# Graph network node block: edge aggregation, layer norm, two-layer MLP, residual

A Trainium2 kernel in raw Bass, and a series of changes to it. Each change is traced through the code, then its result is given.

The kernel processes nodes in 15 batches of two to four 128-row tiles, and each batch draws its edge lists from one or two groups. The Pool queue gathers node rows into `xr` and edge rows into `ell` and scatters results. The Scalar queue applies masks and activations and forms most high parts of split operands. The Vector queue reduces edge lists by trees, computes layer-norm moments and most low parts, and adds the residual, while the Tensor queue transposes `cat` and runs `layer1` and `layer2` over 120 chunks. Small rings of buffers, indexed by batch, group or chunk, carry data between the queues, and counted semaphores such as `hi_done`, `lo_done`, `masked` and `tree_done` order every handover.

## The inputs

The reference program's inputs, by name, type and shape:

~~~text
x: float32 [6250, 256]
src: int32 [106250]
dst: int32 [106250]
edge_attr_96: float32 [106250, 96]
L0_gnn_u: float32 [8, 64]
L0_gnn_W1: float32 [608, 1024]
L0_gnn_b1: float32 [1024]
L0_gnn_W2: float32 [1024, 256]
L0_gnn_b2: float32 [256]
~~~

## The kernel

This version passes the check below. Parts that the changes do not touch are left out, as marked.

~~~python
import itertools
import concourse.bass as bass
from concourse import mybir
P = 128
def gnn_block(nc, x, dst, edge, u, W1, b1, W2, b2, out):
    f32, f32r, i32, bf16 = mybir.dt.float32, mybir.dt.float32r, mybir.dt.int32, mybir.dt.bfloat16
    ALU, ACT, AX = mybir.AluOpType, mybir.ActivationFunctionType, mybir.AxisListType
    N, D = x.shape
    NE, F = edge.shape
    G = u.shape[1]
    H = W1.shape[1]
    HC = H // P
    K = D + 3 * F
    assert K + G == W1.shape[0]
    KC = K // P
    KR = K - KC * P
    CAT = KC * P + 3 * KR
    FMAX = 3.3895e38
    EPS = 1e-5
    PER = -(-N // P)
    TWICE = PER * P - N
    LOW = [2, 2, 5, 5, 8, 8, 9, 9, 10, 10, 10, 10, 10, 10, 11, 11, 12, 12, 12, 12, 13, 13, 13, 13, 14, 14, 14, 14, 15, 15, 15, 15,
           15, 15, 15, 15, 16, 16, 16, 16, 17, 17, 17, 17, 18, 18, 18, 18, 20]
    CAP = [15, 15, 15, 15, 16, 16, 17, 17, 17, 17, 17, 17, 18, 18, 19, 19, 19, 19, 19, 19, 20, 20, 20, 20, 21, 21, 21, 21, 22, 22,
           22, 22, 23, 23, 24, 24, 24, 24, 25, 25, 27, 27, 28, 28, 29, 31, 32, 35, 40]
    assert len(LOW) == len(CAP) == PER
    BATCHES = [[(4, 5)], [(6, 7)], [(8, 9), (44,)], [(10, 11), (45,)], [(12, 13), (46,)], [(14, 15), (47,)], [(16, 17), (48,)],
               [(18, 19), (42, 43)], [(20, 21), (40, 41)], [(22, 23), (38, 39)], [(24, 25), (36, 37)], [(26, 27), (34, 35)],
               [(28, 29), (32, 33)], [(0, 1), (2, 3)], [(30, 31)]]
    NB = len(BATCHES)
    NCH = NB * HC
# ... lines 32 to 43 left out
    assert sorted(tiles) == list(range(PER)) and len(tiles) == PER
    NG = len(groups)
    assert all(len(gs) <= 2 for gs in BATCHES)
    ELL, ES = 56, 26
    assert all(n * (k1 + k2) <= ELL and n * k2 <= ES for _, n, k1, k2, _, _ in groups)
    MASKED = 4
    assert all(k2 <= k1 or a < MASKED for a, _, k1, k2, _, _ in groups)
    KM = max(k2 for _, _, _, k2, _, _ in groups)
    XS = 4
    WARM = 26
    def width(b):
        return len(t_of[b])
    def before_in_slot(b, k):
        older = [c for c in range(b) if width(c) > k]
        return t_of[older[-1]][k] if older else None
    SC = 850
    SR = NE // SC
    STEP = 50
    SPR = SC // STEP
    NS = NE // STEP
    assert SR * SC == NE and SR <= P and SPR * STEP == SC and NS * STEP == NE
    WIN = 21 * STEP
    MEAN = NE // N
    def part(q):
        w = 160 if q <= 8 else 232 if q <= 24 else 304
        return max(0, MEAN * q + STEP // 2 - w // 2), w
    assert max(sum(part(q)) for q in range(PER + 1)) <= WIN
    ON_ACT = list(range(1, 45, 2))
    ON_DVE = [q for q in range(PER + 1) if q not in ON_ACT]
    ROW = 250
    NROW = NE // ROW
    assert NROW * ROW == NE
    def sbuf(name, shape, dt=f32):
        return nc.alloc_sbuf_tensor(name, shape, dt)
# ... lines 78 to 91 left out
    SLOT = (ELL + ES) * F
# ... lines 93 to 141 left out
    def psum(name, shape):
        return nc.alloc_psum_tensor(name, shape, f32)
# ... lines 144 to 146 left out
    S = nc.alloc_semaphore
# ... lines 148 to 168 left out
    dstp = nc.dram_tensor("dstp", [NS + WIN // STEP, STEP], i32, kind="Internal").ap()
    gsum = nc.dram_tensor("gsum", [N, F], f32, kind="Internal").ap()
    gmax = nc.dram_tensor("gmax", [N, F], f32, kind="Internal").ap()
    gcnt = nc.dram_tensor("gcnt", [N, 1], f32, kind="Internal").ap()
    dst_row = dst.rearrange("(r c) -> r c", c=ROW)
    dst_sd = dst.rearrange("(r c) -> r c", c=SC)
    XUSES = [[b for b in range(NB) if b % XS == i] for i in range(XS)]
    def xs_count(b):
        return 16 * sum(width(c) for c in range(b + 1) if c % XS == b % XS)
    def ell_count(g):
        return 32 * sum(groups[c][1] for c in range(g + 1) if c % 2 == g % 2)
    def evac_count(b, bank=1):
        return sum((width(c) + 1) // 2 for c in range(b)) + min(bank + 1, (width(b) + 1) // 2)
    def ybank(b, j):
        return yps[b % 2 * 2 + j // 2]
    def ks(j):
        return slice(j * P, (j + 1) * P)
    EARLY = 8
    assert max(BATCHES[0][0] + BATCHES[1][0]) < EARLY and min(BATCHES[0][0] + BATCHES[1][0]) >= MASKED
    assert width(0) == width(1) == 2 and len(groups) > 2 and g_of[1] == [1]
    def trans_at(b, k):
        return HC - 1 if b == 1 else (2, 3, 5, 6)[k]
    def trans_bank(b, k):
        return yps[2 + b] if b < 2 and k == 1 else tps
    with nc.Block() as block:
        @block.sync
        def _(sp):
            sp.dma_start(sd[0:SR, 0:SC], dst_sd).then_inc(sd_in, 16)
            sp.wait_ge(seam_free, 2)
            sp.dma_start(dstp[0:NS, :], dst.rearrange("(r c) -> r c", c=STEP)).then_inc(dstp_in, 16)
            sp.dma_start(dstp[NS:NS + WIN // STEP, :], tail[:, :]).then_inc(dstp_in, 16)
# ... lines 200 to 203 left out
            for r in range(3):
                sp.dma_start(raw1r[r * KR:(r + 1) * KR, :], W1[KC * P:K, :]).then_inc(w1r_in, 16)
            sp.dma_start(raw2, W2.rearrange("(c p) d -> p c d", p=P)).then_inc(w2_in, 16)
            sp.dma_start(w1u, W1[K:K + G, :]).then_inc(c_in, 16)
            sp.dma_start(u0[:, :], u[0:1, :].rearrange("a g -> g a"), allow_slow_non_contiguous=True).then_inc(c_in, 16)
            sp.dma_start(b1c[:, :], b1.rearrange("(c p) -> p c", p=P), allow_slow_non_contiguous=True).then_inc(c_in, 16)
            sp.dma_start(b2b[:, :], b2.rearrange("(a d) -> a d", a=1).broadcast_to([P, D])).then_inc(c_in, 16)
            sp.wait_ge(flag_ready, 1)
            general = sp.value_load(flag[0:1, 0:1], min_val=0, max_val=1)
# ... lines 213 to 224 left out
        def _(pool):
# ... lines 226 to 250 left out
            pool.wait_ge(w1a_in, 16)
            pool.tensor_copy(w1h[:, 0:2, :], raw1[0]).then_inc(w_pool, 1)
            pool.wait_ge(w_pool, 1)
            pool.tensor_tensor(out=w1l[:, 0:2, :], in0=raw1[0], in1=w1h[:, 0:2, :], op=ALU.subtract).then_inc(w_pool, 1)
            def gather_x(b, ks_):
                if b >= XS and ks_[0] == 0:
                    pool.wait_ge(stored[b % XS], xs_count(b - XS))
                for k in ks_:
                    i = tiles[t_of[b][k]]
                    pool.indirect_dma_start(out=xr[:, b % XS, k, :], out_offset=None, in_=x,
                                            in_offset=bass.IndirectOffsetOnAxis(ap=nid[:, i:i + 1], axis=0)).then_inc(x_in[b % XS], 16)
            def gather_edges(g, idx, lo, kk):
                a, n, k1, k2, _, _ = groups[g]
                for j in range(n):
                    at = (j * (k1 + k2) + lo) * F
                    pool.indirect_dma_start(out=ell[g % 2][:, at:at + kk * F], out_offset=None, in_=edge,
                                            in_offset=bass.IndirectOffsetOnAxis(ap=idx[:, a + j:a + j + 1], axis=0)).then_inc(ell_in[g % 2], 16)
            def gather_group(g):
                _, _, k1, k2, _, _ = groups[g]
                if g >= 2:
                    pool.wait_ge(tree_done, g - 1)
                gather_edges(g, idx1, 0, k1)
                gather_edges(g, idx2, k1, k2)
            def scatter(b):
                for k, t in enumerate(t_of[b]):
                    i = tiles[t]
                    pool.wait_ge(evac_done, evac_count(b, k // 2))
                    pool.indirect_dma_start(out=out, out_offset=bass.IndirectOffsetOnAxis(ap=oidx[:, i:i + 1], axis=0),
                                            in_=xr[:, b % XS, k, :], in_offset=None,
                                            bounds_check=N - 1, oob_is_err=False).then_inc(stored[b % XS], 16)
            pool.wait_ge(idx_ready, 1)
            gather_x(0, [0])
            pool.wait_ge(idx_ready, 2)
            gather_edges(0, idx1, 0, groups[0][2])
            pool.wait_ge(idx_ready, 3)
            gather_edges(0, idx2, groups[0][2], groups[0][3])
            gather_x(0, list(range(1, width(0))))
            pool.wait_ge(flag_ready, 1)
            general = pool.value_load(flag[0:1, 0:1], min_val=0, max_val=1)
            def gather_general(g):
                a, n, _, _, _, _ = groups[g]
                with pool.If(general > 0):
                    pool.wait_ge(g_out, 48)
                    pool.wait_ge(gt_used, g)
                    for j in range(n):
                        for lo, size, rows in ((0, F, gsum), (F, F, gmax), (2 * F, 1, gcnt)):
                            pool.indirect_dma_start(out=gst[:, j, lo:lo + size], out_offset=None, in_=rows,
                                                    in_offset=bass.IndirectOffsetOnAxis(ap=nid[:, a + j:a + j + 1], axis=0)).then_inc(gt_in, 16)
            gather_general(0)
            pool.wait_ge(w_pool, 2)
            gather_group(1)
            for s in range(-1, NB + 1):
                if s + 2 < NB:
                    if s == 0:
                        pool.wait_ge(w_lo, 3)
                    gather_x(s + 2, list(range(width(s + 2))))
                for i, g in enumerate(g_of[s + 1] if s + 1 < NB else []):
                    if g + 1 < NG:
                        gather_general(g + 1)
                    if g == 0:
                        pool.wait_ge(idx_ready, 6)
                        pool.wait_ge(w_lo, 1)
                    if g + 2 < NG:
                        gather_group(g + 2)
# ... lines 315 to 321 left out
        def _(act):
            act.wait_ge(consts, 2)
            act.activation(warm[:, 0:1], pid[:, :], ACT.Sign)
            act.wait_ge(thr_ready, 1)
            act.wait_ge(win_in, 16)
            for i, q in enumerate(ON_ACT):
                lo, w = part(q)
                act.wait_ge(act_counts, max(i - 1, 0))
                act.activation(junka[i % 2][:, 0:w], dw[:, lo:lo + w], ACT.Sign, bias=thrh[:, q:q + 1], scale=-1.0,
                               accum_out=cnt[:, q:q + 1]).then_inc(act_counts, 1)
            act.wait_ge(w1b_in, 16)
            act.activation(w1h[:, 2:4, :], raw1[1], ACT.Copy).then_inc(w_hi, 1)
            act.wait_ge(w1r_in, 48)
            act.activation(w1r[:, :], raw1r[0:3 * KR, :], ACT.Copy).then_inc(w_hi, 1)
            act.wait_ge(w2_in, 16)
            act.activation(w2h[:, :, :], raw2, ACT.Copy).then_inc(w_hi, 1)
            act.activation(warm[:, 1:2], pid[:, :], ACT.Sqrt)
            def root(b):
                n = width(b)
                act.wait_ge(var_ready, b + 1)
                act.activation(sd_[:, b % 2, 0:n], ve[:, b % 2, 0:n], ACT.Sqrt).then_inc(std_ready, 1)
            def mask(g, piece=0, pieces=1):
                a, n, k1, k2, _, _ = groups[g]
                if g == 0:
                    act.wait_ge(mask_ready, 1)
                if g == 1 and piece == 0:
                    act.wait_ge(bias_ps, 1)
                if g == 2:
                    act.wait_ge(mask_ready, 2)
                if piece == 0:
                    act.wait_ge(ell_in[g % 2], ell_count(g))
                for at in range(n * k2 * piece // pieces, n * k2 * (piece + 1) // pieces):
                    j, e = at // k2, at % k2
                    src = (j * (k1 + k2) + k1 + e) * F
                    last = act.activation(es[g % 2][:, at * F:(at + 1) * F], ell[g % 2][:, src:src + F], ACT.Copy, scale=mk[:, a + j, e:e + 1])
                if piece == pieces - 1 or g == 0:
                    last.then_inc(masked, 1)
            def relu(C):
                cols = width(C // HC) * P
                m = C % HC
                act.wait_ge(l1_done, C + 1)
                act.wait_ge(lo_done, max(C - 1, 0))
                act.activation(hf[C % 2][:, 0:cols], l1ps[C % 2][:, 0:cols], ACT.Relu, bias=b1e[:, m:m + 1])
                act.wait_ge(l2_done, max(C - 2, 0))
                act.activation(hh[C % 3][:, 0:cols], l1ps[C % 2][:, 0:cols], ACT.Relu, bias=b1e[:, m:m + 1]).then_inc(hi_done, 1)
            def norm(b, k):
                old = before_in_slot(b, k)
                if k == 0:
                    act.wait_ge(ln_done, b + 1)
                    if b:
                        act.wait_ge(xb_done, b)
                if old is not None:
                    act.wait_ge(trans_done, old + 1)
                act.activation(cat[:, k, 0:D], xr[:, b % XS, k, :], ACT.Relu, bias=off[:, b % 2, k:k + 1], scale=rs[:, b % 2, k:k + 1]).then_inc(h_done, 1)
            def means(g):
                a, n, _, _, k, t = groups[g]
                act.wait_ge(tree_done, g + 1)
                for j in range(n):
                    c, sc = cat[:, k + j, :], rc[:, a + j:a + j + 1]
                    act.activation(c[:, D + 2 * F:KC * P], c[:, D:D + F - KR], ACT.Copy, scale=sc)
                    act.activation(c[:, KC * P:CAT].rearrange("p (r k) -> p r k", k=KR), c[:, None, D + F - KR:D + F].broadcast_to([P, 3, KR]),
                                   ACT.Copy, scale=sc).then_inc(outs_done, 1)
            def in_hi(b, k):
                act.wait_ge(trans_done, t_of[b][k] + 1)
                if k == 0 and b >= 2:
                    act.wait_ge(l1_done, (b - 1) * HC)
                act.activation(inh[b % 2][:, :, ks(k)], trans_bank(b, k)[:, :].rearrange("p (c n) -> p c n", n=P), ACT.Copy).then_inc(hiT_done, 1)
            def rem_in_hi(b):
                n = width(b)
                act.wait_ge(trans_done, t_of[b][-1] + 1)
                act.activation(inr[b % 2][:, 0:n * P], tpr[0:3 * KR, 0:n * P], ACT.Copy).then_inc(rem_hi, 1)
            def groups_in(b):
                return g_of[b] if b < NB else []
            def in_high(b, k):
                if b < NB and k < width(b):
                    in_hi(b, k)
                    if k == width(b) - 1:
                        rem_in_hi(b)
            mask(0, 0, 2)
            root(0)
            norm(0, 0)
            norm(0, 1)
            means(0)
            in_high(0, 0)
            in_high(0, 1)
            mask(1, 0, 2)
            act.wait_ge(bias_set, 1)
            relu(0)
# ... lines 410 to 417 left out
            relu(5)
            mask(2, 0, 2)
            means(1)
            relu(6)
            relu(7)
            in_high(1, 0)
            in_high(1, 1)
            mask(2, 1, 2)
            root(2)
            mask(3, 0, 2)
            for s in range(1, NB):
                b = s + 1
                n, gs, ahead = width(b) if b < NB else 0, groups_in(b), groups_in(b + 1)
                for m in range(HC):
                    if m == 1:
                        for k in range(min(n, 1)):
                            norm(b, k)
                    if m == 2:
                        for k in range(1, min(n, 2)):
                            norm(b, k)
                        if n:
                            means(gs[0])
                    if m == 3:
                        in_high(b, 0)
                        for k in range(2, n):
                            norm(b, k)
                    if m == 4:
                        in_high(b, 1)
                    if m == 5 and len(gs) > 1:
                        means(gs[1])
                    if m == 6:
                        in_high(b, 2)
                    if m == 7:
                        in_high(b, 3)
                    relu(s * HC + m)
                    if m == 0 and len(gs) > 1:
                        mask(gs[1], 1, 2)
                    if m == 6 and ahead:
                        root(b + 1)
                    if 4 <= m < 7 and ahead:
                        mask(ahead[0], m - 4, 3)
                    if m == 7 and len(ahead) > 1:
                        mask(ahead[1], 0, 2)
        @block.tensor
        def _(pe):
# ... lines 463 to 473 left out
            def transposes(b, k):
# ... lines 475 to 479 left out
                if t >= 2 or trans_bank(b, k) is tps and t:
                    pe.wait_ge(loT_done, t if trans_bank(b, k) is tps else t_of[b][0])
                for c in range(KC):
                    pe.transpose(trans_bank(b, k)[:, ks(c)], cat[:, k, ks(c)], ident[:, :])
                if k == 0 and b:
                    pe.wait_ge(rem_lo, b)
                pe.transpose(tpr[0:3 * KR, ks(k)], cat[:, k, KC * P:CAT], ident[:, :]).then_inc(trans_done, 1)
            def layer1(C):
                b, m = C // HC, C % HC
                cols = width(b) * P
                if m == 0:
                    pe.wait_ge(hiT_done, t_of[b][-1] + 1)
                if C >= 2:
                    pe.wait_ge(hi_done, C - 1)
                ps = l1ps[C % 2][:, 0:cols]
                for wt in (w1h, w1l):
                    if C == 0 and wt is w1l:
                        pe.wait_ge(w_pool, 2)
                    for c in range(KC):
                        if C == 0 and wt is w1l and c == 2:
                            pe.wait_ge(w_lo, 1)
                        pe.matmul(ps, wt[:, c, ks(m)], inh[b % 2][:, c, 0:cols], start=(c == 0 and wt is w1h), stop=False)
                if m == 0:
                    pe.wait_ge(loT_done, t_of[b][-1] + 1)
                for c in range(KC):
                    pe.matmul(ps, w1h[:, c, ks(m)], inl[b % 2][:, c, 0:cols], start=False, stop=False)
                if m == 0:
                    pe.wait_ge(rem_lo, b + 1)
                if C == 0:
                    pe.wait_ge(w_lo, 2)
                pe.matmul(ps, w1r[:, ks(m)], inr[b % 2][:, 0:cols], start=False, stop=True).then_inc(l1_done, 1)
            def layer2(C):
                b, m = C // HC, C % HC
                n = width(b)
                if m == 0:
                    if b >= 2:
                        pe.wait_ge(evac_done, evac_count(b - 2))
                pe.wait_ge(hi_done, C + 1)
                for j in range(n):
                    for wt in (w2h, w2l):
                        pe.matmul(ybank(b, j)[:, j % 2 * D:(j % 2 + 1) * D], hh[C % 3][:, ks(j)], wt[:, m, :],
                                  start=(m == 0 and j % 2 == 0 and wt is w2h), stop=False, skip_group_check=True)
                pe.wait_ge(lo_done, C + 1)
                for j in range(n):
                    last = pe.matmul(ybank(b, j)[:, j % 2 * D:(j % 2 + 1) * D], hl[C % 3][:, ks(j)], w2h[:, m, :],
                                     start=False, stop=(m == HC - 1), skip_group_check=True)
                last.then_inc(l2_done, 1)
            pe.wait_ge(w_pool, 1)
            pe.wait_ge(warm_up, 1)
            for _ in range(WARM):
                pe.matmul(yps[3][:, 0:2 * P], w1h[:, 0, 0:P], w1h[:, 1, 0:2 * P], start=True, stop=True)
            transposes(0, 0)
            transposes(0, 1)
            for C in range(NCH):
                s, m = C // HC, C % HC
                if C == 0:
                    pe.wait_ge(w_hi, 2)
                if C == 2:
                    pe.wait_ge(w_hi, 3)
                    pe.wait_ge(w_lo, 3)
                if C == HC:
                    layer2(C - 2)
                layer1(C)
                if C >= 2 and C != HC:
                    layer2(C - 2)
                for k in range(width(s + 1) if s + 1 < NB else 0):
                    if trans_at(s + 1, k) == m:
                        transposes(s + 1, k)
            for C in range(NCH - 2, NCH):
                layer2(C)
        @block.vector
        def _(dve):
            V = dve
# ... lines 553 to 556 left out
            V.tensor_tensor(out=gcmp, in0=brow[:, None, :].broadcast_to([SR, SPR, P]),
                            in1=sd[0:SR, 0:SC].rearrange("p (r c) -> p r c", c=STEP)[:, :, 0:1].broadcast_to([SR, SPR, P]), op=ALU.is_gt).then_inc(coarse, 1)
            dve.wait_ge(consts, 2)
            V.tensor_scalar(out=lim[:, :], in0=pid[:, :], scalar1=float(P - 1), scalar2=float(TWICE), op0=ALU.is_equal, op1=ALU.mult).then_inc(dve_step, 1)
            dve.wait_ge(dve_step, next(step))
            V.tensor_scalar(out=thr[:, :], in0=thr[:, :], scalar1=lim[:, 0:1], scalar2=None, op0=ALU.subtract).then_inc(dve_step, 1)
            dve.wait_ge(dve_step, next(step))
            V.tensor_scalar(out=thrh[:, :], in0=thr[:, :], scalar1=-0.5, scalar2=None, op0=ALU.add).then_inc(thr_ready, 1)
# ... lines 565 to 572 left out
            V.tensor_scalar(out=lorow[:, :], in0=lorow[:, :], scalar1=0.0, scalar2=None, op0=ALU.max).then_inc(e_step, 1)
            V.tensor_tensor(out=t1[:, :], in0=lowrow[:, :], in1=caprow[:, :], op=ALU.subtract).then_inc(t1_step, 1)
            V.tensor_scalar(out=last1[:, :], in0=lowrow[:, :], scalar1=-1.0, scalar2=float(NE), op0=ALU.mult, op1=ALU.add)
            V.memset(badw[:, 1:4, :], 0.0)
            dve.wait_ge(t1_step, 1)
            dve.wait_ge(e_step, 1)
            V.scalar_tensor_tensor(out=lohalf[:, :], in0=wcrow[:, :], scalar=0.5, in1=lorow[:, :], op0=ALU.mult, op1=ALU.add).then_inc(e_step, 1)
            V.tensor_scalar(out=last2[:, :], in0=t1[:, :], scalar1=float(NE), scalar2=None, op0=ALU.add)
            dve.wait_ge(seam_in, 16)
# ... lines 582 to 585 left out
            for i, q in enumerate(ON_DVE):
                lo, w = part(q)
                dve.wait_ge(dve_counts, max(i - 1, 0))
                V.tensor_scalar(out=junkd[i % 2][:, 0:w], in0=dw[:, lo:lo + w], scalar1=thr[:, q:q + 1], scalar2=0.0, op0=ALU.is_lt, op1=ALU.add,
                                accum_out=cnt[:, q:q + 1]).then_inc(dve_counts, 1)
            dve.wait_ge(dve_counts, len(ON_DVE))
            dve.wait_ge(act_counts, len(ON_ACT))
            odd = slice(ON_ACT[0], ON_ACT[-1] + 1, 2)
# ... lines 594 to 606 left out
            def order(r):
                V.max(out=top[:, r * 8:(r + 1) * 8], in_=key[:, :]).then_inc(dve_step, 1)
                dve.wait_ge(dve_step, next(step))
            def without(r):
                V.match_replace(out=key[:, :], in_to_replace=top[:, r * 8:(r + 1) * 8], in_values=key[:, :], imm_value=-1.0).then_inc(dve_step, 1)
                dve.wait_ge(dve_step, next(step))
# ... lines 613 to 633 left out
            def overlap(i):
                w = i.stop - i.start
                return V.tensor_tensor(out=mk[:, i, :], in0=iotak[:, None, :].broadcast_to([P, w, KM]), in1=t1[:, i, None].broadcast_to([P, w, KM]), op=ALU.is_ge)
# ... lines 637 to 645 left out
            indices(late)
            V.tensor_tensor(out=t1[:, late], in0=t1[:, late], in1=s2[:, late], op=ALU.subtract).then_inc(dve_step, 1)
            V.tensor_tensor(out=ef[:, :], in0=ef[:, :], in1=s2[:, :], op=ALU.subtract)
            V.tensor_scalar(out=rc[:, :], in0=dg[:, :], scalar1=1.0, scalar2=None, op0=ALU.max)
# ... lines 650 to 658 left out
            overlap(slice(0, MASKED)).then_inc(mb_step, 1)
            V.tensor_tensor(out=mb[:, :, :], in0=iotak[:, None, :].broadcast_to([P, MASKED, KM]), in1=ef[:, 0:MASKED, None].broadcast_to([P, MASKED, KM]), op=ALU.is_lt).then_inc(mb_step, 1)
            dve.wait_ge(bad_ps, 1)
            V.tensor_copy(bad[0:1, :], yps[3][0:1, 0:2]).then_inc(dve_step, 1)
# ... lines 663 to 668 left out
            with dve.If(general > 0):
                dve.wait_ge(w_pool, 2)
                V.memset(eT[F:F + 1, :], 1.0).then_inc(g_upd, 1)
                for p, (rows_, first, op) in enumerate(((F + 1, 0.0, ALU.add), (F, -FMAX, ALU.max))):
# ... lines 673 to 682 left out
                        V.drain()
                        V.sem_inc(g_used, 1)
                    V.sem_inc(g_done, 1)
                dve.wait_ge(g_out, 48)
            def slots(buf, n, per, lo, hi):
                return buf[:, 0:n * per * F].rearrange("p (n e) -> p n e", n=n)[:, :, lo * F:hi * F]
            def tree_head(g):
                a, n, k1, k2, _, _ = groups[g]
                e, s = ell[g % 2], es[g % 2]
                dve.wait_ge(masked, g + 1)
                if g == 0:
                    at = (k1 + k2 + k1) * F
                    dve.wait_ge(ell_in[0], ell_count(0))
                    V.tensor_tensor(out=s[:, k2 * F:2 * k2 * F].rearrange("p (e f) -> p e f", f=F), in0=e[:, at:at + k2 * F].rearrange("p (e f) -> p e f", f=F),
                                    in1=mk[:, a + 1, 0:k2, None].broadcast_to([P, k2, F]), op=ALU.mult).then_inc(dve_step, 1)
                    dve.wait_ge(dve_step, next(step))
                for lo in range(0, k1, k2):
                    w = min(k2, k1 - lo)
                    if lo:
                        dve.wait_ge(dve_step, next(step))
                    V.tensor_tensor(out=slots(s, n, k2, 0, w), in0=slots(s, n, k2, 0, w), in1=slots(e, n, k1 + k2, lo, lo + w), op=ALU.add).then_inc(dve_step, 1)
                dve.wait_ge(dve_step, next(step))
                if k2 > k1:
                    for j in range(n):
                        w2 = e[:, (j * (k1 + k2) + k1) * F:(j + 1) * (k1 + k2) * F].rearrange("p (e f) -> p e f", f=F)
                        V.tensor_tensor(out=w2, in0=w2, in1=mb[:, a + j, 0:k2, None].broadcast_to([P, k2, F]), op=ALU.min).then_inc(dve_step, 1)
                        dve.wait_ge(dve_step, next(step))
            def halve(out_, buf, n, per, size, op):
                h = size - size // 2
                return V.tensor_tensor(out=slots(buf, n, per, 0, size // 2) if out_ is None else out_, in0=slots(buf, n, per, 0, size // 2),
                                       in1=slots(buf, n, per, h, size), op=op)
            def tree_mid(g):
                a, n, k1, k2, _, _ = groups[g]
                halve(None, ell[g % 2], n, k1 + k2, k1 + k2, ALU.max)
                halve(None, es[g % 2], n, k2, k2, ALU.add).then_inc(dve_step, 1)
                dve.wait_ge(dve_step, next(step))
            def tree_tail(g):
                a, n, k1, k2, k, t = groups[g]
                b = next(c for c in range(NB) if g in g_of[c])
                mx, sm = k1 + k2 - (k1 + k2) // 2, k2 - k2 // 2
                old = [before_in_slot(b, k + j) for j in range(n)]
                while mx > 1 or sm > 1:
                    if mx == 2 or sm == 2:
                        for o in old:
                            if o is not None:
                                dve.wait_ge(trans_done, o + 1)
                    if sm > 1:
                        last = halve(cat[:, k:k + n, D:D + F] if sm == 2 else None, es[g % 2], n, k2, sm, ALU.add)
                        sm -= sm // 2
                    if mx > 1:
                        last = halve(cat[:, k:k + n, D + F:D + 2 * F] if mx == 2 else None, ell[g % 2], n, k1 + k2, mx, ALU.max)
                        mx -= mx // 2
                    if mx > 1 or sm > 1:
                        last.then_inc(dve_step, 1)
                        dve.wait_ge(dve_step, next(step))
                last.then_inc(tree_done, 1)
                with dve.If(general > 0):
                    dve.wait_ge(outs_done, t + n)
                    dve.wait_ge(gt_in, 48 * (t + n))
                    dve.wait_ge(tree_done, g + 1)
                    V.sem_inc(dve_turn, 1)
                    for j in range(n):
                        c, st = cat[:, k + j, :], gst[:, j, :]
                        V.tensor_copy(c[:, D:D + F], st[:, 0:F])
                        V.tensor_scalar(out=r2[:, 0, 0:1], in0=st[:, 2 * F:2 * F + 1], scalar1=1.0, scalar2=None, op0=ALU.min)
                        V.tensor_scalar(out=r2[:, 0, 1:2], in0=st[:, 2 * F:2 * F + 1], scalar1=1.0, scalar2=None, op0=ALU.max)
                        V.drain()
                        V.reciprocal(r2[:, 0, 2:3], r2[:, 0, 1:2])
                        V.drain()
                        V.tensor_scalar(out=c[:, D + F:D + 2 * F], in0=st[:, F:2 * F], scalar1=r2[:, 0, 0:1], scalar2=None, op0=ALU.mult)
                        V.tensor_scalar(out=c[:, D + 2 * F:KC * P], in0=st[:, 0:F - KR], scalar1=r2[:, 0, 2:3], scalar2=None, op0=ALU.mult)
                        V.tensor_scalar(out=c[:, KC * P:CAT].rearrange("p (r k) -> p r k", k=KR), in0=st[:, None, F - KR:F].broadcast_to([P, 3, KR]),
                                        scalar1=r2[:, 0, 2:3], scalar2=None, op0=ALU.mult)
                        V.drain()
                    V.sem_inc(gt_used, 1)
                V.sem_inc(over_done, 1)
            def moments(b):
                n = width(b)
                dve.wait_ge(x_in[b % XS], xs_count(b))
                for k in range(n):
                    last = V.bn_stats(out=stats[:, k, :], in_=xr[:, b % XS, k, :])
                last.then_inc(dve_step, 1)
                dve.wait_ge(dve_step, next(step))
                for k in range(n):
                    last = V.bn_aggr(out=mv[:, b % 2, k, :], in_=stats[:, k, :])
                last.then_inc(dve_step, 1)
                dve.wait_ge(dve_step, next(step))
                V.tensor_scalar(out=ve[:, b % 2, 0:n], in0=mv[:, b % 2, 0:n, 1], scalar1=EPS, scalar2=None, op0=ALU.add).then_inc(var_ready, 1)
            def scales(b):
                p, n = b % 2, width(b)
                dve.wait_ge(std_ready, b + 1)
                V.reciprocal(r0[:, p, 0:n], sd_[:, p, 0:n]).then_inc(dve_step, 1)
                dve.wait_ge(dve_step, next(step))
                V.tensor_tensor(out=r2[:, p, 0:n], in0=r0[:, p, 0:n], in1=r0[:, p, 0:n], op=ALU.mult).then_inc(dve_step, 1)
                dve.wait_ge(dve_step, next(step))
                V.tensor_tensor(out=r2[:, p, 0:n], in0=r2[:, p, 0:n], in1=ve[:, p, 0:n], op=ALU.mult).then_inc(dve_step, 1)
                dve.wait_ge(dve_step, next(step))
                V.tensor_scalar(out=r2[:, p, 0:n], in0=r2[:, p, 0:n], scalar1=-0.5, scalar2=1.5, op0=ALU.mult, op1=ALU.add).then_inc(dve_step, 1)
                dve.wait_ge(dve_step, next(step))
                V.tensor_tensor(out=rs[:, p, 0:n], in0=r0[:, p, 0:n], in1=r2[:, p, 0:n], op=ALU.mult).then_inc(dve_step, 1)
                dve.wait_ge(dve_step, next(step))
                V.scalar_tensor_tensor(out=off[:, p, 0:n], in0=mv[:, p, 0:n, 0], scalar=-1.0, in1=rs[:, p, 0:n], op0=ALU.mult, op1=ALU.mult).then_inc(ln_done, 1)
            def lo(C):
                cols = width(C // HC) * P
                dve.wait_ge(hi_done, C + 1)
                if C >= 3:
                    dve.wait_ge(l2_done, C - 2)
                V.tensor_tensor(out=hl[C % 3][:, 0:cols], in0=hf[C % 2][:, 0:cols], in1=hh[C % 3][:, 0:cols], op=ALU.subtract).then_inc(lo_done, 1)
            def in_lo(b, k):
                dve.wait_ge(hiT_done, t_of[b][k] + 1)
                V.tensor_tensor(out=inl[b % 2][:, :, ks(k)], in0=trans_bank(b, k)[:, :].rearrange("p (c n) -> p c n", n=P), in1=inh[b % 2][:, :, ks(k)], op=ALU.subtract).then_inc(loT_done, 1)
            def rem_in_lo(b):
                n = width(b)
                dve.wait_ge(rem_hi, b + 1)
                V.tensor_tensor(out=inr[b % 2][2 * KR:3 * KR, 0:n * P], in0=tpr[2 * KR:3 * KR, 0:n * P], in1=inr[b % 2][2 * KR:3 * KR, 0:n * P], op=ALU.subtract).then_inc(rem_lo, 1)
            def residual(b):
                n = width(b)
                dve.wait_ge(h_done, t_of[b][-1] + 1)
                for j in range(0, n, 2):
                    w = min(2, n - j)
                    last = V.tensor_tensor(out=xr[:, b % XS, j:j + w, :], in0=xr[:, b % XS, j:j + w, :], in1=cat[:, j:j + w, 0:D], op=ALU.add)
                last.then_inc(dve_step, 1)
                dve.wait_ge(dve_step, next(step))
                for j in range(0, n, 2):
                    w = min(2, n - j)
                    last = V.tensor_tensor(out=xr[:, b % XS, j:j + w, :], in0=xr[:, b % XS, j:j + w, :], in1=b2b[:, None, :].broadcast_to([P, w, D]), op=ALU.add)
                last.then_inc(xb_done, 1)
            def output(b):
                n = width(b)
                dve.wait_ge(l2_done, (b + 1) * HC)
                dve.wait_ge(xb_done, b + 1)
                for j in range(0, n, 2):
                    w = min(2, n - j)
                    V.tensor_tensor(out=xr[:, b % XS, j:j + w, :], in0=ybank(b, j)[:, 0:w * D].rearrange("p (j d) -> p j d", d=D),
                                    in1=xr[:, b % XS, j:j + w, :], op=ALU.add).then_inc(evac_done, 1)
            def in_low(b, k):
                if b < NB and k < width(b):
                    in_lo(b, k)
                    if k == width(b) - 1:
                        rem_in_lo(b)
            tree_head(0)
            V.sem_inc(warm_up, 1)
            moments(0)
            tree_mid(0)
            scales(0)
            tree_tail(0)
            dve.wait_ge(w_hi, 1)
            V.tensor_tensor(out=w1l[:, 2:4, :], in0=raw1[1], in1=w1h[:, 2:4, :], op=ALU.subtract).then_inc(w_lo, 1)
            in_low(0, 0)
            in_low(0, 1)
            dve.wait_ge(w_hi, 2)
            V.tensor_tensor(out=w1r[KR:2 * KR, :], in0=raw1r[KR:2 * KR, :], in1=w1r[KR:2 * KR, :], op=ALU.subtract).then_inc(w_lo, 1)
            dve.wait_ge(mb_step, 2)
            V.tensor_tensor(out=mk[:, 0:MASKED, :], in0=mk[:, 0:MASKED, :], in1=mb[:, :, :], op=ALU.mult).then_inc(mb_step, 1)
            dve.wait_ge(bias_ps, 1)
            V.tensor_tensor(out=b1e[:, :], in0=yps[0][:, 0:HC], in1=b1c[:, :], op=ALU.add).then_inc(bias_set, 1)
            dve.wait_ge(w_hi, 3)
            V.tensor_tensor(out=w2l[:, :, :], in0=raw2, in1=w2h[:, :, :], op=ALU.subtract).then_inc(w_lo, 1)
            overlap(late).then_inc(mask_ready, 1)
            moments(1)
            lo(0)
            tree_head(1)
            lo(1)
            tree_mid(1)
            lo(2)
            residual(0)
            scales(1)
            lo(3)
            tree_tail(1)
            lo(4)
            V.tensor_scalar(out=oidx[:, :], in0=ti_[:, :], scalar1=lim[:, 0:1], scalar2=8192.0, op0=ALU.is_lt, op1=ALU.mult).then_inc(dve_step, 1)
            dve.wait_ge(mb_step, 3)
            V.tensor_scalar(out=mb[:, :, :], in0=mk[:, 0:MASKED, :], scalar1=2.0, scalar2=-1.0, op0=ALU.mult, op1=ALU.add).then_inc(mb_step, 1)
            dve.wait_ge(dve_step, next(step))
            V.tensor_tensor(out=oidx[:, :], in0=oidx[:, :], in1=nid[:, :], op=ALU.add)
            dve.wait_ge(mb_step, 4)
            V.tensor_scalar(out=mb[:, :, :], in0=mb[:, :, :], scalar1=FMAX, scalar2=None, op0=ALU.mult)
            lo(5)
            lo(6)
            in_low(1, 0)
            in_low(1, 1)
            moments(2)
            residual(1)
            scales(2)
            tree_head(2)
            for s in range(1, NB + 1):
                b = s + 1
                n, gs = (width(b), g_of[b]) if b < NB else (0, [])
                for m in range(HC):
                    if s * HC + m - 1 < NCH:
                        lo(s * HC + m - 1)
                    if m == 0 and n:
                        tree_mid(gs[0])
                    if m == 1 and n:
                        tree_tail(gs[0])
                    if m == 2:
                        output(s - 1)
                        if len(gs) > 1:
                            tree_head(gs[1])
                    if m == 3:
                        in_low(b, 0)
                        if len(gs) > 1:
                            tree_mid(gs[1])
                    if m == 4:
                        in_low(b, 1)
                        if len(gs) > 1:
                            tree_tail(gs[1])
                    if m == 5 and s + 2 < NB:
                        moments(s + 2)
                    if m == 6:
                        in_low(b, 2)
                        if n:
                            residual(b)
                    if m == 7:
                        in_low(b, 3)
                        if s + 2 < NB:
                            scales(s + 2)
                            tree_head(g_of[s + 2][0])
_INS = ["x", "dst", "edge_attr_96", "L0_gnn_u", "L0_gnn_W1", "L0_gnn_b1", "L0_gnn_W2", "L0_gnn_b2"]
def kernel(**inputs):
    import numpy as _np
    import concourse.bacc as _bacc
    from concourse import mybir as _mybir
    from concourse.bass_utils import run_bass_kernel_spmd as _run
    nc = _bacc.Bacc("TRN2", target_bir_lowering=False, num_devices=1)
    arrays, args = {}, []
    for name in _INS:
        a = _np.ascontiguousarray(inputs[name])
        arrays[f"in_{name}"] = a
        args.append(nc.dram_tensor(f"in_{name}", a.shape, _mybir.dt.from_np(a.dtype), kind="ExternalInput").ap())
    shape = inputs["x"].shape
    args.append(nc.dram_tensor("out_y", shape, _mybir.dt.float32, kind="ExternalOutput").ap())
# ... lines 915 to 918 left out
~~~

## The check

Each version is built for the chip and then run in the instruction-level simulator with its race detector on. The run must end, and the outputs must be finite and agree with the reference within bounds. A version can fail by a data race (a PSUM bank conflict among them), a semaphore race, a deadlock, NaN or inf, wrong values, a read of memory that it has not written, or a refusal by the build. The simulator fills memory that was never written with NaN and refuses most reads of bytes that still belong to an earlier tile.

## Change 1, to the kernel above

This one passes the check and is taken as given; a later change starts from it.

~~~diff
--- before.py
+++ after.py
@@ -50,7 +50,7 @@
     assert all(k2 <= k1 or a < MASKED for a, _, k1, k2, _, _ in groups)
     KM = max(k2 for _, _, _, k2, _, _ in groups)
     XS = 4
-    WARM = 26
+    WARM = 46
     def width(b):
         return len(t_of[b])
     def before_in_slot(b, k):
@@ -278,6 +278,10 @@
                     pool.indirect_dma_start(out=out, out_offset=bass.IndirectOffsetOnAxis(ap=oidx[:, i:i + 1], axis=0),
                                             in_=xr[:, b % XS, k, :], in_offset=None,
                                             bounds_check=N - 1, oob_is_err=False).then_inc(stored[b % XS], 16)
+            pool.wait_ge(w_hi, 1)
+            pool.wait_ge(w_pool, 2)
+            pool.tensor_tensor(out=w1r[KR:2 * KR, :], in0=raw1r[KR:2 * KR, :], in1=w1r[KR:2 * KR, :], op=ALU.subtract).then_inc(w_pool, 1)
+            pool.wait_ge(w_pool, 3)
             pool.wait_ge(idx_ready, 1)
             gather_x(0, [0])
             pool.wait_ge(idx_ready, 2)
@@ -285,6 +289,8 @@
             pool.wait_ge(idx_ready, 3)
             gather_edges(0, idx2, groups[0][2], groups[0][3])
             gather_x(0, list(range(1, width(0))))
+            pool.wait_ge(w_hi, 3)
+            pool.tensor_tensor(out=w2l[:, :, :], in0=raw2, in1=w2h[:, :, :], op=ALU.subtract).then_inc(w_pool, 1)
             pool.wait_ge(flag_ready, 1)
             general = pool.value_load(flag[0:1, 0:1], min_val=0, max_val=1)
             def gather_general(g):
@@ -302,7 +308,7 @@
             for s in range(-1, NB + 1):
                 if s + 2 < NB:
                     if s == 0:
-                        pool.wait_ge(w_lo, 3)
+                        pool.wait_ge(w_pool, 4)
                     gather_x(s + 2, list(range(width(s + 2))))
                 for i, g in enumerate(g_of[s + 1] if s + 1 < NB else []):
                     if g + 1 < NG:
@@ -329,10 +335,10 @@
                 act.wait_ge(act_counts, max(i - 1, 0))
                 act.activation(junka[i % 2][:, 0:w], dw[:, lo:lo + w], ACT.Sign, bias=thrh[:, q:q + 1], scale=-1.0,
                                accum_out=cnt[:, q:q + 1]).then_inc(act_counts, 1)
+            act.wait_ge(w1r_in, 48)
+            act.activation(w1r[:, :], raw1r[0:3 * KR, :], ACT.Copy).then_inc(w_hi, 1)
             act.wait_ge(w1b_in, 16)
             act.activation(w1h[:, 2:4, :], raw1[1], ACT.Copy).then_inc(w_hi, 1)
-            act.wait_ge(w1r_in, 48)
-            act.activation(w1r[:, :], raw1r[0:3 * KR, :], ACT.Copy).then_inc(w_hi, 1)
             act.wait_ge(w2_in, 16)
             act.activation(w2h[:, :, :], raw2, ACT.Copy).then_inc(w_hi, 1)
             act.activation(warm[:, 1:2], pid[:, :], ACT.Sqrt)
@@ -397,7 +403,6 @@
                     in_hi(b, k)
                     if k == width(b) - 1:
                         rem_in_hi(b)
-            mask(0, 0, 2)
             root(0)
             norm(0, 0)
             norm(0, 1)
@@ -506,7 +511,7 @@
                 if m == 0:
                     pe.wait_ge(rem_lo, b + 1)
                 if C == 0:
-                    pe.wait_ge(w_lo, 2)
+                    pe.wait_ge(w_pool, 3)
                 pe.matmul(ps, w1r[:, ks(m)], inr[b % 2][:, 0:cols], start=False, stop=True).then_inc(l1_done, 1)
             def layer2(C):
                 b, m = C // HC, C % HC
@@ -536,7 +541,7 @@
                     pe.wait_ge(w_hi, 2)
                 if C == 2:
                     pe.wait_ge(w_hi, 3)
-                    pe.wait_ge(w_lo, 3)
+                    pe.wait_ge(w_pool, 4)
                 if C == HC:
                     layer2(C - 2)
                 layer1(C)
@@ -689,13 +694,14 @@
             def tree_head(g):
                 a, n, k1, k2, _, _ = groups[g]
                 e, s = ell[g % 2], es[g % 2]
-                dve.wait_ge(masked, g + 1)
                 if g == 0:
-                    at = (k1 + k2 + k1) * F
                     dve.wait_ge(ell_in[0], ell_count(0))
-                    V.tensor_tensor(out=s[:, k2 * F:2 * k2 * F].rearrange("p (e f) -> p e f", f=F), in0=e[:, at:at + k2 * F].rearrange("p (e f) -> p e f", f=F),
-                                    in1=mk[:, a + 1, 0:k2, None].broadcast_to([P, k2, F]), op=ALU.mult).then_inc(dve_step, 1)
+                    V.tensor_tensor(out=s[:, 0:n * k2 * F].rearrange("p (n e f) -> p n e f", n=n, f=F),
+                                    in0=e[:, 0:n * (k1 + k2) * F].rearrange("p (n e f) -> p n e f", n=n, f=F)[:, :, k1:k1 + k2, :],
+                                    in1=mk[:, a:a + n, 0:k2, None].broadcast_to([P, n, k2, F]), op=ALU.mult).then_inc(dve_step, 1)
                     dve.wait_ge(dve_step, next(step))
+                else:
+                    dve.wait_ge(masked, g)
                 for lo in range(0, k1, k2):
                     w = min(k2, k1 - lo)
                     if lo:
@@ -826,18 +832,14 @@
             tree_mid(0)
             scales(0)
             tree_tail(0)
-            dve.wait_ge(w_hi, 1)
+            dve.wait_ge(w_hi, 2)
             V.tensor_tensor(out=w1l[:, 2:4, :], in0=raw1[1], in1=w1h[:, 2:4, :], op=ALU.subtract).then_inc(w_lo, 1)
             in_low(0, 0)
             in_low(0, 1)
-            dve.wait_ge(w_hi, 2)
-            V.tensor_tensor(out=w1r[KR:2 * KR, :], in0=raw1r[KR:2 * KR, :], in1=w1r[KR:2 * KR, :], op=ALU.subtract).then_inc(w_lo, 1)
             dve.wait_ge(mb_step, 2)
             V.tensor_tensor(out=mk[:, 0:MASKED, :], in0=mk[:, 0:MASKED, :], in1=mb[:, :, :], op=ALU.mult).then_inc(mb_step, 1)
             dve.wait_ge(bias_ps, 1)
             V.tensor_tensor(out=b1e[:, :], in0=yps[0][:, 0:HC], in1=b1c[:, :], op=ALU.add).then_inc(bias_set, 1)
-            dve.wait_ge(w_hi, 3)
-            V.tensor_tensor(out=w2l[:, :, :], in0=raw2, in1=w2h[:, :, :], op=ALU.subtract).then_inc(w_lo, 1)
             overlap(late).then_inc(mask_ready, 1)
             moments(1)
             lo(0)
@@ -859,17 +861,19 @@
             V.tensor_scalar(out=mb[:, :, :], in0=mb[:, :, :], scalar1=FMAX, scalar2=None, op0=ALU.mult)
             lo(5)
             lo(6)
+            lo(7)
             in_low(1, 0)
             in_low(1, 1)
             moments(2)
             residual(1)
+            lo(8)
             scales(2)
             tree_head(2)
             for s in range(1, NB + 1):
                 b = s + 1
                 n, gs = (width(b), g_of[b]) if b < NB else (0, [])
                 for m in range(HC):
-                    if s * HC + m - 1 < NCH:
+                    if HC < s * HC + m - 1 < NCH:
                         lo(s * HC + m - 1)
                     if m == 0 and n:
                         tree_mid(gs[0])
~~~

## Change 2, on top of change 1

~~~diff
--- before.py
+++ after.py
@@ -348,19 +348,17 @@
                 act.activation(sd_[:, b % 2, 0:n], ve[:, b % 2, 0:n], ACT.Sqrt).then_inc(std_ready, 1)
             def mask(g, piece=0, pieces=1):
                 a, n, k1, k2, _, _ = groups[g]
-                if g == 0:
-                    act.wait_ge(mask_ready, 1)
                 if g == 1 and piece == 0:
                     act.wait_ge(bias_ps, 1)
-                if g == 2:
-                    act.wait_ge(mask_ready, 2)
+                if g <= 2:
+                    act.wait_ge(mask_ready, g)
                 if piece == 0:
                     act.wait_ge(ell_in[g % 2], ell_count(g))
                 for at in range(n * k2 * piece // pieces, n * k2 * (piece + 1) // pieces):
                     j, e = at // k2, at % k2
                     src = (j * (k1 + k2) + k1 + e) * F
                     last = act.activation(es[g % 2][:, at * F:(at + 1) * F], ell[g % 2][:, src:src + F], ACT.Copy, scale=mk[:, a + j, e:e + 1])
-                if piece == pieces - 1 or g == 0:
+                if piece == pieces - 1:
                     last.then_inc(masked, 1)
             def relu(C):
                 cols = width(C // HC) * P
~~~

`mask` now waits for `mask_ready` to reach `g` for groups up to 2, and increments `masked` only on a group's final piece. Two things are to be checked: whether `masked` still counts exactly what `tree_head` waits for, and whether `mask_ready` reaches 1 and 2 without depending on work queued behind `mask(1, 0, 2)` and `mask(2, 0, 2)`.

In the version it starts from, `tree_head(0)` multiplies by `mk` itself and waits for no `masked`, while every later `tree_head(g)` runs `dve.wait_ge(masked, g)`. No printed call masks group 0, so the deleted `or g == 0` and `if g == 0` change no printed call. For `g >= 1` the increment still hangs on `piece == pieces - 1`: piece 1 of 2, or piece 2 of 3 for `ahead[0]`. Groups are finished in rising order, so `masked` equals `g` exactly when groups 1 to `g` are complete.

`mask(2, ...)` already waited for `mask_ready` at 2, so only the wait for 1 in group 1's calls is new. Even the printed increment, `overlap(late).then_inc(mask_ready, 1)`, supplies it. Ahead of that line the Vector queue needs from the Scalar queue `act_counts`, `std_ready`, `outs_done` in the general branch, `hiT_done` at 2, `rem_hi` at 1 and `w_hi` at 2.

Those come from the `ON_ACT` loop, the weight copies, `root(0)`, `means(0)` and the two `in_high(0, ...)` calls, all queued ahead of `mask(1, 0, 2)`. The wait on `bias_ps` stood there already. No circle forms, and the new wait only adds order.

Verdict: it passes the check.

Result: the version passed the check.

## Change 3, on top of change 2

~~~diff
--- before.py
+++ after.py
@@ -187,7 +187,7 @@
     assert max(BATCHES[0][0] + BATCHES[1][0]) < EARLY and min(BATCHES[0][0] + BATCHES[1][0]) >= MASKED
     assert width(0) == width(1) == 2 and len(groups) > 2 and g_of[1] == [1]
     def trans_at(b, k):
-        return HC - 1 if b == 1 else (2, 3, 5, 6)[k]
+        return HC - 1 if b == 1 else (3, 4, 6, 7)[k]
     def trans_bank(b, k):
         return yps[2 + b] if b < 2 and k == 1 else tps
     with nc.Block() as block:
@@ -438,21 +438,21 @@
                     if m == 2:
                         for k in range(1, min(n, 2)):
                             norm(b, k)
-                        if n:
-                            means(gs[0])
-                    if m == 3:
+                    if m == 3 and n:
+                        means(gs[0])
+                    if m == 4:
                         in_high(b, 0)
                         for k in range(2, n):
                             norm(b, k)
-                    if m == 4:
+                    if m == 5:
                         in_high(b, 1)
-                    if m == 5 and len(gs) > 1:
+                    if m == 6 and len(gs) > 1:
                         means(gs[1])
-                    if m == 6:
+                    if m == 7:
                         in_high(b, 2)
+                    relu(s * HC + m)
                     if m == 7:
                         in_high(b, 3)
-                    relu(s * HC + m)
                     if m == 0 and len(gs) > 1:
                         mask(gs[1], 1, 2)
                     if m == 6 and ahead:
@@ -540,10 +540,10 @@
                 if C == 2:
                     pe.wait_ge(w_hi, 3)
                     pe.wait_ge(w_pool, 4)
-                if C == HC:
+                if C and m == 0:
                     layer2(C - 2)
                 layer1(C)
-                if C >= 2 and C != HC:
+                if C >= 2 and m:
                     layer2(C - 2)
                 for k in range(width(s + 1) if s + 1 < NB else 0):
                     if trans_at(s + 1, k) == m:
@@ -838,6 +838,8 @@
             V.tensor_tensor(out=mk[:, 0:MASKED, :], in0=mk[:, 0:MASKED, :], in1=mb[:, :, :], op=ALU.mult).then_inc(mb_step, 1)
             dve.wait_ge(bias_ps, 1)
             V.tensor_tensor(out=b1e[:, :], in0=yps[0][:, 0:HC], in1=b1c[:, :], op=ALU.add).then_inc(bias_set, 1)
+            dve.wait_ge(w_hi, 3)
+            V.tensor_tensor(out=w2l[:, :, :], in0=raw2, in1=w2h[:, :, :], op=ALU.subtract).then_inc(w_lo, 1)
             overlap(late).then_inc(mask_ready, 1)
             moments(1)
             lo(0)
@@ -859,7 +861,6 @@
             V.tensor_scalar(out=mb[:, :, :], in0=mb[:, :, :], scalar1=FMAX, scalar2=None, op0=ALU.mult)
             lo(5)
             lo(6)
-            lo(7)
             in_low(1, 0)
             in_low(1, 1)
             moments(2)
@@ -871,6 +872,8 @@
                 b = s + 1
                 n, gs = (width(b), g_of[b]) if b < NB else (0, [])
                 for m in range(HC):
+                    if m == 0:
+                        in_low(s, 3)
                     if HC < s * HC + m - 1 < NCH:
                         lo(s * HC + m - 1)
                     if m == 0 and n:
@@ -881,22 +884,20 @@
                         output(s - 1)
                         if len(gs) > 1:
                             tree_head(gs[1])
-                    if m == 3:
+                    if m == 3 and len(gs) > 1:
+                        tree_mid(gs[1])
+                    if m == 4:
                         in_low(b, 0)
                         if len(gs) > 1:
-                            tree_mid(gs[1])
-                    if m == 4:
+                            tree_tail(gs[1])
+                    if m == 5:
                         in_low(b, 1)
-                        if len(gs) > 1:
-                            tree_tail(gs[1])
-                    if m == 5 and s + 2 < NB:
-                        moments(s + 2)
-                    if m == 6:
+                        if s + 2 < NB:
+                            moments(s + 2)
+                    if m == 6 and n:
+                        residual(b)
+                    if m == 7:
                         in_low(b, 2)
-                        if n:
-                            residual(b)
-                    if m == 7:
-                        in_low(b, 3)
                         if s + 2 < NB:
                             scales(s + 2)
                             tree_head(g_of[s + 2][0])
~~~

Transposes and their companions move later, the Vector queue computes `w2l` from `raw2`, and the `lo(7)` before `in_low(1, 0)` is dropped. Two things are to be checked: whether `raw2` still holds `W2` and `w2l` has no unordered reader at that subtraction, and whether `lo` runs once for every `C`, in the order that waits on `lo_done` assume.

In the version it starts from, the Pool queue computes `w2l` from `raw2` and raises `w_pool` to 4. It then passes `pool.wait_ge(w_pool, 4)` and issues `gather_x(2, ...)` into `xr[:, 2, ...]`. That gather uses neither `w2l` nor `w2h`; the wait holds it back until the last read of `raw2`, which points to the staging area `raw2` lying in the bytes of `xr`.

The new Vector subtraction reads `raw2` after `dve.wait_ge(w_hi, 3)` alone, and its `w_lo` increment is not awaited by that gather, whose path needs `w_lo` only at 1, from `w1l`. The gather's DMA can thus be landing in `xr` while the Vector queue reads the same bytes as `W2`: a data race. `w2l` is also written a second time, while the Tensor queue's wait for `w2l` is `w_pool` at 4.

`lo(7)` is lost as well: the prologue runs 0 to 6 and 8, and `HC < s * HC + m - 1` admits only 9 and up. `lo_done` ends at 119 while `layer2(119)` waits for 120. That lies far behind the subtraction, which stands ahead of `lo(0)`.

Verdict: it fails with a data race.

Result: the version failed with a data race.

~~~text
RaceCondition: Single-core race (core 0)
READ(xr) without proper synchronization with prior op WRITE(xr) that updates x_in2 to 16, but this READ only waited on x_in2 >= 0. The prior op is SDMA packets on SWDGE queue 0 (qPoolDynamic) engines 0,1,2,3,4,5,6,7,8,9,10,11,12,13,14,15 (#17 on engine 0).
Prior Instruction I-311 :  PL DMACopy out=[dt.float32@xr_set+2048:[[4096, 128], [1, 256]]] in=[dt.float32@in_x_set:[[256, 6250], [1, 256]], dt.int32@nid_set+8:[[49, 128], [1, 1]], R[Pool_last_index_309]] queue=qPoolDynamic mode=Copy oob_is_err=True cce_op=AluOpType.bypass single_packet=False ant_dge_precooked=False  update:S[x_in2]+=16
[cut]
~~~

## Change 4, on top of change 2

~~~diff
--- before.py
+++ after.py
@@ -401,6 +401,7 @@
                     in_hi(b, k)
                     if k == width(b) - 1:
                         rem_in_hi(b)
+            mask(0, 0, 2)
             root(0)
             norm(0, 0)
             norm(0, 1)
@@ -509,7 +510,7 @@
                 if m == 0:
                     pe.wait_ge(rem_lo, b + 1)
                 if C == 0:
-                    pe.wait_ge(w_pool, 3)
+                    pe.wait_ge(w_lo, 2)
                 pe.matmul(ps, w1r[:, ks(m)], inr[b % 2][:, 0:cols], start=False, stop=True).then_inc(l1_done, 1)
             def layer2(C):
                 b, m = C // HC, C % HC
~~~

The Scalar queue again runs `mask(0, 0, 2)` before `root(0)`, and the first `w1r` matmul waits for `w_lo` at 2 instead of `w_pool` at 3. Two things are to be checked: whether writes of `es[0]` for group 0 by the Scalar and Vector queues are ordered, and whether `w_lo` reaches 2 once the middle band of `w1r` is final.

`tree_head(0)` writes slots 0 to `n * k2 - 1` of `es[0]` on the Vector queue, and for `g == 0` it waits only for `ell_in[0]`. The restored `mask(0, 0, 2)` writes the lower half of those slots on the Scalar queue. As piece 0 of 2 it raises no `masked`, so the two writers have no order.

Its reads go wrong already. Each activation takes `scale=mk[:, a + j, e:e + 1]`, and `overlap` writes `mk` on the Vector queue. The call now runs `act.wait_ge(mask_ready, g)` with `g = 0`, which holds from the start. Its only other wait, `ell_in[0]` at 64, counts Pool gathers released by `idx_ready`, which announces indices and not `mk`. The Scalar read of `mk` is unordered with its write: a data race at the first activation of the call.

The `w1r` wait is a further fault. The one printed `w_lo` increment left is the one for `w1l`, and the middle band reports on `w_pool`, so `w_lo` never reaches 2 and the Tensor queue would stop there. That matmul needs `hiT_done` at 2 from `in_high(0, ...)`, queued behind `mask(0, 0, 2)`, so the race comes first.

Verdict: it fails with a data race.

Result: the version failed with a data race.

~~~text
RaceCondition: Single-core race (core 0)
READ(mk) without proper synchronization with prior op WRITE(mk) which is DVE instruction #67, but this READ is only synchronized with DVE instructions through #64.
Prior Instruction I-6848 : DVE TensorTensor wait:S[dve_step]>=18 out=[dt.float32@mk_set+80:[[980, 128], [1, 80]]] in=[dt.float32@iotak_set:[[20, 128], [0, 4], [1, 20]], dt.float32@t1_set+4:[[49, 128], [1, 4], [0, 20]]] op=AluOpType.is_ge  update:S[mask_ready]++1
Current Instruction I-1551 : ACT Activation wait:S[ell_in0]>=64 out=[dt.float32@work_set+5376:[[15744, 128], [1, 96]]] in=[dt.float32@work_set+768:[[15744, 128], [1, 96]], 0, dt.float32@mk_set+80:[[980, 128], [1, 1]], 0] func=ActivationFunctionType.Copy 
~~~

## Change 5, on top of change 2

~~~diff
--- before.py
+++ after.py
@@ -864,14 +864,13 @@
             in_low(1, 1)
             moments(2)
             residual(1)
-            lo(8)
             scales(2)
             tree_head(2)
             for s in range(1, NB + 1):
                 b = s + 1
                 n, gs = (width(b), g_of[b]) if b < NB else (0, [])
                 for m in range(HC):
-                    if HC < s * HC + m - 1 < NCH:
+                    if s * HC + m - 1 < NCH:
                         lo(s * HC + m - 1)
                     if m == 0 and n:
                         tree_mid(gs[0])
~~~

The `lo(8)` before `scales(2)` is removed, and the stage loop calls `lo(s * HC + m - 1)` without the lower bound `HC`. Two things are to be checked: whether `hf[1]` and `hl[1]` still belong to `C = 7` whenever `lo(7)` uses them, and whether `lo_done` at `C + 1` means that `hl[C % 3]` holds the low part of `C`.

The prologue still runs `lo(7)` after `lo(6)`, which brings `lo_done` to 8. Without the lower bound, `s = 1, m = 0` calls `lo(1 * 8 + 0 - 1)`, which is `lo(7)` again, and `m = 1` calls `lo(8)`.

`hf` has two buffers, so `hf[1]` serves `C = 7` and `C = 9`. `relu(9)` overwrites it after `lo_done` at 8, which the first `lo(7)` satisfies, and after `l1_done` at 10, which on top of batch 1's inputs needs `hi_done` at 8 and, through `layer2(6)`, `lo_done` at 7. `norm(2, 0)`, queued before it, needs `scales(2)` and `residual(1)`, both ahead of the stage loop on the Vector queue. The second `lo(7)` waits for `hi_done` at 8 and `l2_done` at 5; neither covers `relu(9)`. Its read of `hf[1]` therefore races with that write.

The count slips too: the repeat raises `lo_done` to 9 before `lo(8)` runs, so `layer2(8)` could read `hl[2]` before the low part of 8 is there. The repeat also rewrites `hl[1]`, which `layer2(7)` reads. The slip follows the repeat's completion, so the read of `hf[1]` comes first.

Verdict: it fails with a data race.

Result: the version failed with a data race.

~~~text
RaceCondition: Single-core race (core 0)
READ(hff) without proper synchronization with prior op WRITE(hff) which is Activation instruction #109, but this READ is only synchronized with Activation instructions through #94.
Prior Instruction I-1687 : ACT Activation wait:S[lo_done]>=8 out=[dt.float32@hff_set+512:[[1024, 128], [1, 256]]] in=[dt.float32@l1ps1_set:[[512, 128], [1, 256]], dt.float32@b1e_set+1:[[8, 128], [1, 1]], 1, 0] func=ActivationFunctionType.Relu 
Current Instruction I-7247 : DVE TensorTensor wait:S[l2_done]>=5 out=[dt.float32r@hl1_set:[[512, 128], [1, 256]]] in=[dt.float32@hff_set+512:[[1024, 128], [1, 256]], dt.float32r@hh1_set:[[512, 128], [1, 256]]] op=AluOpType.subtract  update:S[lo_done]++1
~~~
